# A change to a kernel

A Trainium2 kernel in Tile for eight cores. Each change is traced through the code before it is run; then its result is given, and at the end why.

## The inputs

From the reference program:

~~~python
kernel_name = 'mk_vit_tower_d1_tok_img2048_r4_a6f3b7'
~~~

The reference program's inputs, by name, type and shape, before any split over the cores:

~~~text
x: bfloat16 [16, 192, 64, 2]
L0_tok_log_dt: bfloat16 [192]
L0_tok_B_ri: bfloat16 [192, 64, 2]
L0_tok_inv_A_real: bfloat16 [192, 64]
L0_tok_A_imag: bfloat16 [192, 64]
L0_attn_weight_qkv: bfloat16 [3072, 512]
L0_attn_weight_proj: bfloat16 [512, 2048]
L0_ffn_router_weight: bfloat16 [64, 512]
L0_ffn_router_bias: bfloat16 [64]
L0_ffn_expert_bias: bfloat16 [64, 512]
~~~

## The kernel

This version passes the check below.

~~~python
import math
from contextlib import ExitStack
import ml_dtypes
import numpy as np
from concourse import mybir
from concourse.libnrt import PhysicalAddress
from concourse.replica_groups import get_dma_mask_from_physical, logical_to_physical_core_id
from concourse.kernels.custom_comms.mesh import tile_mesh_alltoall_device, tile_mesh_allgather_device
F32 = mybir.dt.float32
I32 = mybir.dt.int32
I16 = mybir.dt.int16
BF16 = mybir.dt.bfloat16
ACT = mybir.ActivationFunctionType
ALU = mybir.AluOpType
AX = mybir.AxisListType
NCORE = 8
B, H, N, L = 16, 192, 64, 512
HL = H // NCORE
CB = B // NCORE
TOK = CB * H
NA = L // 128
NH, NKV, D = 16, 4, 128
E_ = 64
GROUPS = [list(range(8))]
TWO_PI = 2.0 * math.pi
SIN_SCALE = TWO_PI * (1.0 - 1e-6) / 65536.0
NEG = -1.0e30
EPS = 1e-5
def input_shard_spec():
    ax = ("core_a", "core_b", "hbm")
    return {
        "x": (None, ax, None, None),
        "L0_tok_log_dt": (ax,),
        "L0_tok_B_ri": (ax, None, None),
        "L0_tok_inv_A_real": (ax, None),
        "L0_tok_A_imag": (ax, None),
        "L0_attn_weight_qkv": (ax, None),
        "L0_attn_weight_proj": (None, ax),
    }
NW = HL * 128
NG = 2 * HL * NA
B1, B0 = 8, 16
HM = 16
NM = HM * (B1 + B0)
ND = (HL - HM) * 128
KF, KR = 100, 56
MAGIC = 12582912.0
MAGIC_TURN = MAGIC * 65536.0
def _route(arm):
    rank = arm.logical % NCORE
    phys = [logical_to_physical_core_id(arm.logical - rank + r, arm.node_id_4) for r in range(NCORE)]
    masks = [get_dma_mask_from_physical(p, phys[0]) for p in phys]
    return rank, PhysicalAddress.from_phys(phys[0], node_id=arm.node_id_4), masks
def _tables():
    bf = ml_dtypes.bfloat16
    df = np.zeros((KF, NW + NG), np.float32)
    dr = np.zeros((KR, NM + NG + ND), np.float32)
    for h in range(HL):
        for piece in range(3):
            row = 32 * piece + h
            df[row, NG + h * 128 : NG + (h + 1) * 128] = np.arange(128) - 64
            for g in range(2):
                o = g * HL * NA + h * NA
                df[row, o : o + NA] = 128.0 * np.arange(NA) + 64
        for piece in range(2):
            row = 32 * piece + h
            if h < HM:
                dr[row, h * B1 : (h + 1) * B1] = B0 * np.arange(B1)
                o = HM * B1 + h * B0
                dr[row, o : o + B0] = np.arange(B0)
            else:
                o = NM + NG + (h - HM) * 128
                dr[row, o : o + 128] = np.arange(128)
            for g in range(2):
                o = g * HL * NA + h * NA
                dr[row, NM + o : NM + o + NA] = 128.0 * np.arange(NA)
    df[96, NG:] = 1.0
    df[97, : HL * NA] = 1.0
    df[98, HL * NA : NG] = 1.0
    df[99, NG:] = 1.0
    off = np.zeros((128, 128), np.float32)
    q = 16384.0
    off[96, 0::2] = q
    off[97, 0::2], off[97, 1::2] = q, -q
    off[98, :] = 2 * q
    off[99] = MAGIC
    swap = np.zeros((128, 128), np.float32)
    swap[np.arange(128), np.arange(128) ^ 1] = 1.0
    ident = np.eye(128, dtype=np.float32)
    i = np.arange(128)
    mask0 = np.where(i[None, :] <= i[:, None], 0.0, NEG)
    mask1 = np.where(np.arange(64)[None, :] <= (i % 64)[:, None], 0.0, NEG)
    consts = np.concatenate([ident, off, swap, mask0, mask1], axis=1)
    return df.astype(bf), dr.astype(bf), consts.astype(bf)
def kernel(tc, ins, outs):
    nc = tc.nc
    out = outs[0]
    df_np, dr_np, consts_np = _tables()
    df_d = nc.inline_tensor(df_np)
    dr_d = nc.inline_tensor(dr_np)
    consts_d = nc.inline_tensor(consts_np)
    x, log_dt, B_ri = ins["x"], ins["L0_tok_log_dt"], ins["L0_tok_B_ri"]
    invA, A_im = ins["L0_tok_inv_A_real"], ins["L0_tok_A_imag"]
    wqkv, wproj = ins["L0_attn_weight_qkv"], ins["L0_attn_weight_proj"]
    wr, rb, eb = ins["L0_ffn_router_weight"], ins["L0_ffn_router_bias"], ins["L0_ffn_expert_bias"]
    V, G, A, T = nc.vector, nc.gpsimd, nc.scalar, nc.tensor
    with ExitStack() as st:
        const = st.enter_context(tc.tile_pool(name="const", bufs=1))
        big = st.enter_context(tc.tile_pool(name="big", bufs=1))
        psum = st.enter_context(tc.psum_pool(name="psum", bufs=1))
        ssm_cm = tc.tile_pool(name="ssm", bufs=1)
        ssm = ssm_cm.__enter__()
        def ps(shape, dt, tag, name):
            return psum.tile(shape, dt, tag=tag, bufs={"q": 2, "s": 4, "t": 1, "o": 1}[tag], name=name)
        aim_b = ssm.tile([HL, N], BF16, name="aim_b")
        inv_b = ssm.tile([HL, N], BF16, name="inv_b")
        ldt_b = ssm.tile([HL, 1], BF16, name="ldt_b")
        bri = ssm.tile([HL, N, 2], BF16, name="bri")
        cst = const.tile([128, 576], BF16, name="cst")
        df = ssm.tile([KF, NW + NG], BF16, name="df")
        dr = ssm.tile([KR, NM + NG + ND], BF16, name="dr")
        xin = ssm.tile([128, 3, N * 2], BF16, name="xin")
        wq_nat = ssm.tile([128, 3, 512], BF16, name="wq_nat")
        wp_nat = const.tile([128, 4, 256], BF16, name="wp_nat")
        wr_nat = const.tile([E_, 512], BF16, name="wr_nat")
        rb_t = const.tile([1, E_], BF16, name="rb_t")
        eb_t = const.tile([E_, 512], BF16, name="eb_t")
        nc.sync.dma_start(out=inv_b[:], in_=invA[:, :])
        A.dma_start(out=ldt_b[:], in_=log_dt[:].unsqueeze(1))
        nc.sync.dma_start(out=aim_b[:], in_=A_im[:, :])
        A.dma_start(out=cst[:, 0:256], in_=consts_d[:, 0:256])
        nc.sync.dma_start(out=wr_nat[:], in_=wr[:, :])
        nc.sync.dma_start(out=wq_nat[:], in_=wqkv[:, :].rearrange("(j p) f -> p j f", p=128))
        nc.sync.dma_start(out=dr[:], in_=dr_d[:, :])
        A.dma_start(out=bri[:], in_=B_ri[:, :, :])
        nc.sync.dma_start(out=df[:, 0:1216], in_=df_d[:, 0:1216])
        nc.sync.dma_start(
            out=xin[:],
            in_=x[:, :, :, :].rearrange("c h n r -> (c h) (n r)").rearrange("(j p) f -> p j f", p=128),
        )
        nc.sync.dma_start(out=df[:, 1216:], in_=df_d[:, 1216:])
        nc.sync.dma_start(out=cst[:, 256:], in_=consts_d[:, 256:])
        nc.sync.dma_start(out=wp_nat[:], in_=wproj[:, :].rearrange("(m p) e -> p m e", p=128))
        nc.sync.dma_start(out=rb_t[:], in_=rb[:].unsqueeze(0))
        nc.sync.dma_start(out=eb_t[:], in_=eb[:, :])
        ident = cst[:, 0:128]
        swap = cst[:, 256:384]
        mask0 = cst[:, 384:512]
        mask1 = cst[:, 512:576]
        epst = const.tile([128, 1], F32, name="epst")
        G.memset(epst[:], EPS)
        lr = ssm.tile([KR, 128], BF16, name="lr")
        G.memset(lr[:], 0.0)
        onesd = const.tile([128, 128], BF16, name="onesd")
        G.memset(onesd[:], 1.0 / L)
        ones = const.tile([1, 128], BF16, name="ones")
        G.memset(ones[:], 1.0)
        order = tc.manual_schedule(
            engines={mybir.EngineType.PE, mybir.EngineType.DVE, mybir.EngineType.Activation, mybir.EngineType.Pool}
        )
        order.__enter__()
        warm = ssm.tile([1, 1], F32, name="warm")
        A.activation(warm[:], epst[0:1], ACT.Exp)
        P2 = [HL, N, 2]
        def flat(t):
            return t.rearrange("h n r -> h (n r)")
        def two(ap):
            return ap.unsqueeze(2).broadcast_to(P2)
        dt = ssm.tile([HL, 1], F32, name="dt")
        A.activation(dt[:], ldt_b[:], ACT.Exp)
        eA = ssm.tile(P2, F32, name="eA")
        A.activation(eA[:], two(inv_b[:]), ACT.Exp)
        wrm = const.tile([E_, 1], F32, name="wrm")
        wrc = const.tile([E_, 512], BF16, name="wrc")
        A.activation(wrc[:], wr_nat[:], ACT.Copy, scale=-1.0 / L, accum_out=wrm[:])
        A.activation(wrc[:], wr_nat[:], ACT.Identity, bias=wrm[:])
        wsq = ssm.tile([128, 3], F32, name="wsq")
        wq_c = ssm.tile([128, 3, 512], BF16, name="wq_c")
        A.activation(wq_c[:, 0], wq_nat[:, 0], ACT.Copy, scale=1.0 / L, accum_out=wsq[:, 0:1])
        par = ssm.tile([HL, 5, N, 2], BF16, name="par")
        V.tensor_copy(par[:, 0], ldt_b[:].unsqueeze(2).broadcast_to(P2))
        V.tensor_copy(par[:, 1], two(inv_b[:]))
        V.tensor_copy(par[:, 2, :, 0], aim_b[:])
        V.tensor_scalar(par[:, 2, :, 1], aim_b[:], -1.0, None, op0=ALU.mult)
        lf = ssm.tile([128, 128], BF16, name="lf")
        V.tensor_copy(lf[:], cst[:, 128:256])
        f, fr, re = (ssm.tile(P2, F32, name=n) for n in ("f", "fr", "re"))
        V.tensor_scalar(re[:], eA[:], dt[:], -1.0, op0=ALU.mult, op1=ALU.mult)
        V.tensor_scalar(f[:], two(aim_b[:]), dt[:], 65536.0 / TWO_PI, op0=ALU.mult, op1=ALU.mult)
        rrem = ssm.tile(P2, F32, name="rrem")
        G.tensor_copy(lr[0:HL], flat(re[:]))
        G.tensor_tensor(flat(rrem[:]), flat(re[:]), lr[0:HL], op=ALU.subtract)
        G.tensor_copy(lr[32 : 32 + HL], flat(rrem[:]))
        G.tensor_copy(par[:, 3], two(bri[:, :, 0]))
        G.tensor_copy(par[:, 4, :, 0], bri[:, :, 1])
        G.tensor_scalar(par[:, 4, :, 1], bri[:, :, 1], -1.0, 1.0, op0=ALU.mult, op1=ALU.mult)
        V.tensor_scalar(fr[:], f[:], MAGIC_TURN, MAGIC_TURN, op0=ALU.add, op1=ALU.subtract)
        V.tensor_tensor(fr[:], f[:], fr[:], op=ALU.subtract)
        rem = fr
        for piece in range(3):
            view = lf[32 * piece : 32 * piece + HL, :]
            V.tensor_copy(view, flat(rem[:]))
            if piece < 2:
                nxt = ssm.tile(P2, F32, name=f"rem{piece}")
                V.tensor_tensor(flat(nxt[:]), flat(rem[:]), view, op=ALU.subtract)
                rem = nxt
        prT = ps([128, 5, HL], BF16, "o", "prT")
        for j in range(5):
            T.transpose(prT[:, j], flat(par[:, j]), ident[:HL, :HL])
        wrT = const.tile([128, NA, E_], BF16, name="wrT")
        tp = ps([128, NA, E_], BF16, "t", "tp3")
        for a in range(NA):
            T.transpose(tp[:, a, :], wrc[:, a * 128 : (a + 1) * 128], ident[:E_, :E_])
        def small(name, k=1, dtp=F32):
            return ssm.tile([128, k, HL] if k > 1 else [128, HL], dtp, name=name)
        dtT, eAT, pT = small("dtT"), small("eAT"), small("pT", 3)
        A.activation(dtT[:], prT[:, 0], ACT.Exp)
        A.activation(eAT[:], prT[:, 1], ACT.Exp)
        V.tensor_copy(pT[:], prT[:, 2:5])
        aimT, bT = pT[:, 0], pT[:, 1:3]
        yi = small("yi", 2, I32)
        reT = small("reT")
        V.tensor_tensor(reT[:], eAT[:], dtT[:], op=ALU.mult)
        V.scalar_tensor_tensor(yi[:, 0], aimT, 65536.0 / TWO_PI, dtT[:], op0=ALU.mult, op1=ALU.mult)
        V.scalar_tensor_tensor(yi[:, 1], aimT, 32768.0 / TWO_PI, dtT[:], op0=ALU.mult, op1=ALU.mult)
        th = small("th")
        A.activation(th[:], reT[:], ACT.Tanh, scale=-0.5)
        den, a2 = small("den"), small("a2")
        G.tensor_tensor(den[:], eAT[:], eAT[:], op=ALU.mult)
        G.tensor_tensor(a2[:], aimT, aimT, op=ALU.mult)
        G.tensor_tensor(den[:], den[:], a2[:], op=ALU.add)
        V.tensor_copy(wrT[:], tp[:])
        mm = ssm.tile([128, NM], F32, name="mm")
        gmag = ssm.tile([128, NG], F32, name="gmag")
        mag = ssm.tile([128, HL, B1, B0], BF16, name="mag")
        magf = mag[:].rearrange("p h b c -> p (h b c)")
        for o, n, dst in (
            (0, NM, mm[:]),
            (NM, NG, gmag[:]),
            (NM + NG, 512, magf[:, HM * 128 : HM * 128 + 512]),
            (NM + NG + 512, 512, magf[:, HM * 128 + 512 :]),
        ):
            pr = ps([128, 512], F32, "q", "pr")
            T.matmul(pr[:, :n], lr[:], dr[:, o : o + n], start=True, stop=True)
            A.activation(dst, pr[:, :n], ACT.Exp)
        m1 = mm[:, 0 : HM * B1].rearrange("p (h b) -> p h b", h=HM)
        m0 = mm[:, HM * B1 :].rearrange("p (h b) -> p h b", h=HM)
        for i in range(4):
            hs = slice(4 * i, 4 * i + 4)
            G.tensor_tensor(
                mag[:, hs],
                m1[:, hs].unsqueeze(3).broadcast_to([128, 4, B1, B0]),
                m0[:, hs].unsqueeze(2).broadcast_to([128, 4, B1, B0]),
                op=ALU.mult,
            )
        def low16(ap):
            return ap.bitcast(I16)[..., ::2]
        sn = ssm.tile([128, NW], BF16, name="sn")
        wst = ssm.tile([128, NW], BF16, name="wst")
        def phase(o, n):
            pf = ps([128, 512], F32, "s", "pf")
            T.matmul(pf[:, :n], lf[0:KF, :], df[:, o : o + n], start=True, stop=True)
            return pf
        pfs = {}
        def sine(i):
            pf = pfs.pop(i)
            A.activation(sn[:, i * 512 : (i + 1) * 512], low16(pf[:]), ACT.Sin, scale=SIN_SCALE)
        def weight(eng, i):
            s = slice(i * 512, (i + 1) * 512)
            eng.tensor_tensor(wst[:, s], magf[:, s], sn[:, s], op=ALU.mult)
        V.tensor_reduce(wsq[:, 1:3], wq_nat[:, 1:3], axis=AX.X, op=ALU.add)
        V.tensor_scalar(wsq[:, 1:3], wsq[:, 1:3], 1.0 / L, None, op0=ALU.mult)
        for j in range(3):
            V.tensor_scalar(wq_c[:, j], wq_nat[:, j], wsq[:, j : j + 1], None, op0=ALU.subtract)
        pfg = phase(0, NG)
        ti = ssm.tile([128, NG], I32, name="ti")
        V.tensor_copy(ti[:], pfg[:, :NG])
        A.preload_act_table(ACT.Sin)
        syh = small("syh", 2)
        A.activation(
            syh[:].rearrange("p k h -> p (k h)"),
            low16(yi[:].rearrange("p k h -> p (k h)")),
            ACT.Sin,
            scale=SIN_SCALE,
        )
        gsin = ssm.tile([128, NG], F32, name="gsin")
        A.activation(gsin[:], low16(ti[:]), ACT.Sin, scale=SIN_SCALE)
        pfs[0] = phase(NG, 512)
        sine(0)
        wq_mine = ssm.tile([128, NA, 384], BF16, name="wq_mine")
        for half in range(2):
            tp = ps([128, 2, 512], BF16, "to"[half], "tp")
            for k in range(2):
                for j in range(3):
                    a = half * 2 + k
                    T.transpose(tp[:, k, j * 128 : (j + 1) * 128], wq_c[:, j, a * 128 : (a + 1) * 128], ident)
            (A.copy if half else V.tensor_copy)(wq_mine[:, half * 2 : half * 2 + 2], tp[:, :, 0:384])
        wqT = big.tile([128, NCORE, NA, 384], BF16, name="wqT")
        rx = big.tile([128, NCORE, CB, NA, HL], BF16, name="rx")
        rr = big.tile([128, CB, NCORE, HL], BF16, name="rr")
        wpT = big.tile([128, NCORE, 2, 576], BF16, name="wpT")
        xch = tc.collective(replica_groups=GROUPS, shared_outs=[wqT[:], rx[:], rr[:], wpT[:]], sems=4)
        cc = xch.__enter__()
        def send(i, dst, src, **pattern):
            return i, cc.remote_dma_broadcast_einops(dst, src, remote_sem=cc.sems[i], **pattern)
        def receive(i, inc, dst):
            cc.wait_inc(cc.sems[i], inc, acquire=[dst])
        got_wq = send(
            0, wqT[:].rearrange("p r a e -> p r (a e)"), wq_mine[:].rearrange("p a e -> p (a e)"), repeat="R p f -> S p R f"
        )
        for i in (1, 2):
            pfs[i] = phase(NG + i * 512, 512)
        cT = [ssm.tile([128, B, HL], BF16, name=f"cs{r}") for r in range(2)]
        ct = ps([128, 3, 128], BF16, "o", "ct")
        for j in range(3):
            T.transpose(ct[:, j, :], xin[:, j], ident)
        pfs[3] = phase(NG + 3 * 512, 512)
        sine(1)
        A.copy(cT[0][:].rearrange("p c h -> p (c h)"), ct[:].rearrange("p j q -> p (j q)"))
        weight(G, 0)
        weight(G, 1)
        ct1 = ps([128, B, HL], F32, "t", "ct1")
        T.matmul(ct1[:], swap, cT[0][:], start=True, stop=True)
        for i in (4, 5):
            pfs[i] = phase(NG + i * 512, 512)
        sine(2)
        sine(3)
        A.copy(cT[1][:], ct1[:])
        sine(4)
        sine(5)
        A.preload_act_table_set("natural_log_exp_and_others")
        p, s2, t0 = small("p"), small("s2"), small("t0")
        sy, sh = syh[:, 0], syh[:, 1]
        V.tensor_scalar(p[:], th[:], 1.0, None, op0=ALU.add)
        V.scalar_tensor_tensor(den[:], th[:], 1.0, den[:], op0=ALU.subtract, op1=ALU.mult)
        V.reciprocal(den[:], den[:])
        def b2(ap):
            return ap.unsqueeze(1).broadcast_to([128, 2, HL])
        e1 = small("e1", 2)
        ma, mb, pp, bb, qq = small("ma", 2), small("mb", 2), small("pp", 2), small("bb", 2), small("qq", 2)
        V.scalar_tensor_tensor(bb[:], bT, 2.0, b2(den[:]), op0=ALU.mult, op1=ALU.mult)
        V.scalar_tensor_tensor(s2[:], sh, 2.0, sh, op0=ALU.mult, op1=ALU.mult)
        V.tensor_tensor(e1[:, 1], p[:], sy, op=ALU.mult)
        V.tensor_tensor(t0[:], s2[:], p[:], op=ALU.mult)
        gs = ssm.tile([128, 2, HL, NA], F32, name="gs")
        V.tensor_tensor(gs[:].rearrange("p g h a -> p (g h a)"), gmag[:], gsin[:], op=ALU.mult)
        V.scalar_tensor_tensor(e1[:, 0], th[:], 2.0, t0[:], op0=ALU.mult, op1=ALU.subtract)
        V.tensor_tensor(ma[:], e1[:], b2(eAT[:]), op=ALU.mult)
        V.tensor_tensor(mb[:], e1[:], b2(aimT), op=ALU.mult)
        V.tensor_tensor(pp[:, 0], ma[:, 0], mb[:, 1], op=ALU.subtract)
        V.tensor_tensor(pp[:, 1], mb[:, 0], ma[:, 1], op=ALU.add)
        V.tensor_tensor(ma[:], pp[:], b2(bb[:, 0]), op=ALU.mult)
        V.tensor_tensor(mb[:], pp[:], b2(bb[:, 1]), op=ALU.mult)
        V.tensor_tensor(qq[:, 0], ma[:, 0], mb[:, 1], op=ALU.subtract)
        V.tensor_tensor(qq[:, 1], mb[:, 0], ma[:, 1], op=ALU.add)
        xr = ssm.tile([128, 2, HL, NA], F32, name="xr")
        xi = ssm.tile([128, 2, HL, NA], F32, name="xi")
        g12 = ssm.tile([128, 2, HL, NA], F32, name="g12")
        for dst, k in ((xr, 0), (xi, 1)):
            V.tensor_tensor(
                dst[:],
                gs[:],
                qq[:, k].unsqueeze(1).unsqueeze(3).broadcast_to([128, 2, HL, NA]),
                op=ALU.mult,
            )
        V.tensor_tensor(g12[:, 0], xr[:, 0], xi[:, 1], op=ALU.add)
        V.tensor_tensor(g12[:, 1], xr[:, 1], xi[:, 0], op=ALU.subtract)
        u = ssm.tile([128, 2, HL, NA, B], BF16, name="u")
        def outer(eng, hg, r):
            hs = slice(hg * 8, hg * 8 + 8)
            cv = cT[r][:, :, hs].rearrange("p c h -> p h c").unsqueeze(2).broadcast_to([128, 8, NA, B])
            gv = g12[:, r, hs].unsqueeze(3).broadcast_to([128, 8, NA, B])
            eng.tensor_tensor(u[:, r, hs], cv, gv, op=ALU.mult)
        snd_h = big.tile([128, B, NA, HL], BF16, name="snd_h")
        snd_r = big.tile([128, B, HL], BF16, name="snd_r")
        sq = ssm.tile([128, 3, B, NA, 8], BF16, name="sq")
        def ssm_heads(hg):
            kp = ps([128, 8, NA, B], F32, "s", "kp")
            for h8 in range(8):
                h = hg * 8 + h8
                for r in range(2):
                    T.matmul(
                        kp[:, h8].rearrange("p a c -> p (a c)"),
                        wst[:, h * 128 : (h + 1) * 128],
                        u[:, r, h].rearrange("p a c -> p (a c)"),
                        start=r == 0,
                        stop=r == 1,
                    )
            hv = snd_h[:, :, :, hg * 8 : hg * 8 + 8]
            A.copy(hv.rearrange("p c a h -> p a c h"), kp[:].rearrange("p h a c -> p a c h"))
            return hv
        def norm_sums(hg, src, k, stt, o):
            for a in range(NA):
                T.matmul(
                    stt[:, k, :, o : o + 8], onesd[:], src[:, :, a],
                    start=a == 0, stop=a == NA - 1, skip_group_check=True,
                )
        def norm_scale(stt, hs):
            n = hs.stop - hs.start
            m2, var = (ssm.tile([128, B, n], F32, name=f"{k}{n}") for k in ("m2", "var"))
            A.activation(m2[:], stt[:, 0], ACT.Square)
            V.tensor_tensor(var[:], stt[:, 1], m2[:], op=ALU.subtract)
            A.activation(var[:], var[:], ACT.Ln, bias=epst[:])
            A.activation(snd_r[:, :, hs], var[:], ACT.Exp, scale=-0.5)
        outer(V, 0, 0)
        outer(G, 0, 1)
        outer(G, 2, 0)
        weight(G, 5)
        weight(V, 2)
        outer(V, 1, 0)
        outer(V, 1, 1)
        weight(V, 3)
        h0 = ssm_heads(0)
        weight(V, 4)
        outer(V, 2, 1)
        h1 = ssm_heads(1)
        sttA = ps([128, 2, B, 16], F32, "q", "sttA")
        sttB = ps([128, 2, B, 8], F32, "o", "sttB")
        norm_sums(0, h0, 0, sttA, 0)
        h2 = ssm_heads(2)
        for hg, hv in enumerate((h0, h1, h2)):
            V.tensor_tensor(sq[:, hg], hv, hv, op=ALU.mult)
        norm_sums(0, sq[:, 0], 1, sttA, 0)
        norm_sums(1, h1, 0, sttA, 8)
        norm_sums(1, sq[:, 1], 1, sttA, 8)
        norm_sums(2, h2, 0, sttB, 0)
        norm_sums(2, sq[:, 2], 1, sttB, 0)
        got_x = send(
            1, rx[:].rearrange("p s c a h -> p s (c a h)"), snd_h[:].rearrange("p (s c) a h -> p s (c a h)", c=CB),
            rearrange="R P S F -> S P R F",
        )
        pb, p1s = [[], []], []
        for i in range(2):
            for c in range(CB):
                t = const.tile([128, 4, 64], BF16, name=f"pb{c}{i}")
                G.memset(t[:], 0.0)
                pb[c].append(t)
        for g in range(NKV):
            t = const.tile([128, 2, CB, 192], BF16, name=f"p1_{g}")
            G.memset(t[:, :, 1, 0:64], 0.0)
            p1s.append(t)
        receive(*got_wq, wqT[:])
        norm_scale(sttA, slice(0, 16))
        norm_scale(sttB, slice(16, 24))
        got_r = send(2, rr[:], snd_r[:], rearrange="R p (S c) h -> S p c R h")
        receive(*got_x, rx[:])
        receive(*got_r, rr[:])
        wp_mine = big.tile([128, 2, 576], BF16, name="wp_mine")
        tp = ps([128, 2, 512], BF16, "t", "tp2")
        for k in range(2):
            for m in range(4):
                T.transpose(tp[:, k, m * 128 : (m + 1) * 128], wp_nat[:, m, k * 128 : (k + 1) * 128], ident)
        V.tensor_copy(wp_mine[:, :, 0:512], tp[:])
        rp = ps([128, 2, E_], F32, "s", "rp")
        for k in range(2):
            for m in range(4):
                T.matmul(rp[:, k], wp_nat[:, m, k * 128 : (k + 1) * 128], wrT[:, m], start=m == 0, stop=m == 3)
        A.copy(wp_mine[:, :, 512:576], rp[:])
        rbp = ps([128, E_], F32, "s", "rbp")
        T.matmul(rbp[:], ones[:], rb_t[:], start=True, stop=True)
        rbb = const.tile([128, E_], F32, name="rbb")
        A.copy(rbb[:], rbp[:])
        ssm_cm.__exit__(None, None, None)
        sb = st.enter_context(tc.tile_pool(name="sb", bufs=2, reuse_waits="tile"))
        xT = big.tile([128, NA, TOK], BF16, name="xT")
        rk = rr[:].rearrange("p c r h -> p c (r h)")
        rlo, rhi = rk[:, :, 0:128], rk[:, :, 128:192]
        rq = const.tile([128, 3], F32, name="rq")
        rhc = const.tile([1, CB, 64], BF16, name="rhc")
        def by_token(dst, src):
            for o, n, c, r, h in ((0, 192, 0, 0, 0), (256, 120, 1, 0, 0), (376, 8, 1, 5, 0), (192, 16, 1, 5, 8), (208, 48, 1, 6, 0)):
                if n < HL:
                    G.tensor_copy(dst[:, :, o : o + n], src[:, r, c, :, h : h + n])
                else:
                    G.tensor_copy(
                        dst[:, :, o : o + n].rearrange("p a (r h) -> p a r h", h=HL),
                        src[:, r : r + n // HL, c].rearrange("p r a h -> p a r h"),
                    )
        scale = 1.0 / math.sqrt(D)
        oT = big.tile([128, NH, TOK], BF16, name="oT")
        vs = []
        def project_v():
            for t in range(3):
                vp = ps([128, NKV, D], F32, "q", "vp")
                for a in range(NA):
                    T.matmul(vp[:], xT[:, a, t * 128 : (t + 1) * 128], wqT[:, 1::2, a, 256:384], start=a == 0, stop=a == NA - 1)
                vt = const.tile([128, NKV, D], BF16, name=f"v{t}")
                A.mul(vt[:], vp[:], rq[:, t : t + 1])
                vs.append(vt)
        qkv = []
        for g in range(NKV):
            q0 = const.tile([128, 4, CB, 128], BF16, name=f"q0_{g}")
            q1 = const.tile([128, CB, 4, 64], BF16, name=f"q1_{g}")
            kt = const.tile([128, TOK], BF16, name=f"kt_{g}")
            qkv.append((q0, q1, kt))
        def project(g, i):
            q0, q1, kt = qkv[g]
            blk = g * 6 + i
            pp = ps([128, TOK], F32, "q", "qkp")
            for a in range(NA):
                T.matmul(
                    pp[:].rearrange("p (c r h) -> p c r h", c=CB, r=NCORE),
                    wqT[:, blk // 3, a, (blk % 3) * 128 : (blk % 3 + 1) * 128],
                    rx[:, :, :, a].rearrange("p r c h -> p c r h"),
                    start=a == 0,
                    stop=a == NA - 1,
                )
            v = pp[:].rearrange("p (c s) -> p c s", c=CB)
            lo, hi = v[:, :, 0:128], v[:, :, 128:192]
            if i == 4:
                V.scalar_tensor_tensor(
                    kt[:].rearrange("p (k s) -> p k s", k=3)[:, 0:3:2], lo, scale, rlo, op0=ALU.mult, op1=ALU.mult
                )
                V.scalar_tensor_tensor(
                    kt[:, 128:256].rearrange("p (c s) -> p c s", c=CB), hi, scale, rhi, op0=ALU.mult, op1=ALU.mult
                )
            elif g == 0 and i < 3:
                eng = V.tensor_copy if i % 2 else A.copy
                eng(q0[:, i], lo)
                eng(q1[:, :, i], hi)
            elif i % 2:
                V.tensor_tensor(q0[:, i], lo, rlo, op=ALU.mult)
                V.tensor_tensor(q1[:, :, i], hi, rhi, op=ALU.mult)
            else:
                A.copy(q0[:, i], lo)
                A.copy(q1[:, :, i], hi)
                G.tensor_tensor(q0[:, i], q0[:, i], rlo, op=ALU.mult)
                G.tensor_tensor(q1[:, :, i], q1[:, :, i], rhi, op=ALU.mult)
        class Soft:
            def __init__(self, g, c):
                self.g, self.c = g, c
                self.nm = sb.tile([128, 6], F32, tag="nm", bufs=4, name="nm")
                self.ss = sb.tile([128, 6], F32, tag="ss", bufs=4, name="ss")
                self.rs = sb.tile([128, 6], F32, tag="rs6", bufs=4, name="rs6")
                self.p0 = sb.tile([128, 4, 128], BF16, tag="p0", bufs=4, name="p0")
            def scores0(self):
                q0, _, kt = qkv[self.g]
                ko = self.c * 192 + (0 if self.c == 0 else 64)
                s0 = self.s0 = ps([128, 4, 128], F32, "s", "s0")
                T.matmul(s0[:], ident, mask0.unsqueeze(1).broadcast_to([128, 4, 128]), start=True, stop=False)
                for i in range(4):
                    T.matmul(s0[:, i], q0[:, i, self.c], kt[:, ko : ko + 128], start=False, stop=i == 3)
                V.tensor_reduce(self.nm[:, 0:4], s0[:], axis=AX.X, op=ALU.max, negate=True)
            def scores1(self):
                _, q1, kt = qkv[self.g]
                c = self.c
                mo = 128 if c == 0 else 0
                s1_ = self.s1 = ps([128, 2, 192], F32, "s", "s1_")
                T.matmul(
                    s1_[:, :, mo : mo + 64], ident, mask1.unsqueeze(1).broadcast_to([128, 2, 64]),
                    start=True, stop=False, skip_group_check=True,
                )
                for i in range(2):
                    T.matmul(
                        s1_[:, i], q1[:, c, 2 * i : 2 * i + 2].rearrange("p i s -> p (i s)"), kt[:, c * 192 : c * 192 + 192],
                        start=False, stop=i == 1, skip_group_check=True,
                    )
                V.tensor_reduce(self.nm[:, 4:6], s1_[:], axis=AX.X, op=ALU.max, negate=True)
            def exps0(self):
                for i in range(4):
                    A.activation(
                        self.p0[:, i], self.s0[:, i], ACT.Exp, bias=self.nm[:, i : i + 1], accum_out=self.ss[:, i : i + 1]
                    )
            def exps1(self):
                for i in range(2):
                    A.activation(
                        p1s[self.g][:, i, self.c], self.s1[:, i], ACT.Exp,
                        bias=self.nm[:, 4 + i : 5 + i], accum_out=self.ss[:, 4 + i : 5 + i],
                    )
            def scale0(self):
                p0, rs = self.p0, self.rs
                V.reciprocal(rs[:, 0:4], self.ss[:, 0:4])
                for i in range(4):
                    if i < 3:
                        V.tensor_scalar(p0[:, i], p0[:, i], rs[:, i : i + 1], None, op0=ALU.mult)
                    else:
                        G.tensor_scalar(p0[:, i], p0[:, i], rs[:, i : i + 1], 1.0, op0=ALU.mult, op1=ALU.mult)
            def scale1(self):
                p1, rs, c = p1s[self.g], self.rs, self.c
                V.reciprocal(rs[:, 4:6], self.ss[:, 4:6])
                V.tensor_scalar(p1[:, 0, c], p1[:, 0, c], rs[:, 4:5], None, op0=ALU.mult)
                G.tensor_scalar(p1[:, 1, c], p1[:, 1, c], rs[:, 5:6], 1.0, op0=ALU.mult, op1=ALU.mult)
        def transposed(sm, between=lambda: None):
            g, c = sm.g, sm.c
            p0, p1f = sm.p0, p1s[g][:].rearrange("p i c t -> p i (c t)")
            pt = ps([128, 1024], BF16, "t", "pt")
            for i in range(4):
                T.transpose(pt[:, i * 128 : (i + 1) * 128], p0[:, i], ident)
            ko = 0 if c == 0 else 256
            for i in range(2):
                T.transpose(pt[:, 512 + i * 128 : 640 + i * 128], p1f[:, i, ko : ko + 128], ident)
            for i in range(2):
                T.transpose(pt[:, 768 + i * 128 : 896 + i * 128], p1f[:, i, 128:256], ident)
            pts = sb.tile([128, 768], BF16, tag="pts", bufs=3, name="pts")
            V.tensor_copy(pts[:], pt[:, 0:768])
            between()
            rows = slice(64 * c, 64 * c + 64)
            A.copy(pb[c][g % 2][rows], pt[rows, 768:1024].rearrange("p (i s) -> p i s", i=4))
            return pts
        def values(g, c, pts):
            og = oT[:, 4 * g : 4 * g + 4]
            op = ps([128, 4, 128], F32, "o", "op")
            T.matmul(op[:].rearrange("p i s -> p (i s)"), vs[2 * c][:, g], pts[:, 0:512], start=True, stop=True)
            A.copy(og[:, :, 256 * c : 256 * c + 128], op[:])
            op1 = ps([128, 4, 64], F32, "t", "op1")
            T.matmul(op1[:], vs[1][:, g], pb[c][g % 2][:], start=True, stop=False)
            T.matmul(op1[:], vs[2 * c][:, g], pts[:, 512:768].rearrange("p (i s) -> p i s", i=4), start=False, stop=True)
            V.tensor_copy(og[:, :, 128 + 64 * c : 192 + 64 * c], op1[:])
        every_all = wqT[:].rearrange("p r a e -> p (r a e)").rearrange("p (t r l) -> p t r l", t=3, r=NCORE)
        to0 = tc.collective(replica_groups=GROUPS, shared_outs=[wqT[:]], sems=3)
        lgs, accs = {}, {}
        def proj(t, heads, first=False):
            ts = slice(t * 128, (t + 1) * 128)
            if first:
                lgs[t] = ps([128, E_], F32, "s" if t == 1 else "q", "lg")
                if t < 2:
                    accs[t] = [(ps([128, 512], F32, "s" if t else "q", "acc"), 0, 512)]
                else:
                    accs[t] = [(ps([128, 256], F32, "s", f"acc{o}"), o, 256) for o in (0, 256)]
                for a in range(NA):
                    T.matmul(lgs[t][:], xT[:, a, ts], wrT[:, a], start=a == 0, stop=False, skip_group_check=True)
                    for acc, o, n in accs[t]:
                        if o <= a * 128 < o + n:
                            T.matmul(acc[:, a * 128 - o : (a + 1) * 128 - o], xT[:, a, ts], ident, start=a * 128 == o, stop=False)
            def logits(k):
                T.matmul(
                    lgs[t][:], oT[:, k, ts], wpT[:, k // 2, k % 2, 512:576], start=False, stop=k == NH - 1, skip_group_check=True
                )
            def rows(k, part):
                acc, o, n = part
                T.matmul(acc[:], oT[:, k, ts], wpT[:, k // 2, k % 2, o : o + n], start=False, stop=k == NH - 1)
            if len(accs[t]) == 1:
                for k in heads:
                    rows(k, accs[t][0])
                    logits(k)
            else:
                for part in accs[t]:
                    for k in heads:
                        rows(k, part)
                    if part is accs[t][0]:
                        for k in heads:
                            logits(k)
        def ffn(t):
            parts, lg = accs[t], lgs[t]
            w = lambda shape, name, dtp=F32: sb.tile(shape, dtp, tag=name, name=name)
            st6, mv, rs = w([128, 2, 6], "st6"), w([128, 2], "mv"), w([128, 1], "rs")
            for i, (acc, o, n) in enumerate(parts):
                V.bn_stats(st6[:, i], acc[:])
            V.bn_aggr(mv[:], st6[:, 0 : len(parts)])
            A.activation(rs[:], mv[:, 1:2], ACT.Ln, bias=epst[:])
            A.activation(rs[:], rs[:], ACT.Exp, scale=-0.5)
            yield
            lo, t8 = w([128, E_], "lo"), w([128, 8], "t8")
            V.scalar_tensor_tensor(lo[:], lg[:], rs[:], rbb[:], op0=ALU.mult, op1=ALU.add)
            V.max(t8[:], lo[:])
            nmx, e, z, e8, sk = w([128, 1], "nmx"), w([128, E_], "e"), w([128, 1], "z"), w([128, 8], "e8"), w([128, 1], "sk")
            V.tensor_scalar(nmx[:], t8[:, 0:1], -1.0, None, op0=ALU.mult)
            A.activation(e[:], lo[:], ACT.Exp, bias=nmx[:], accum_out=z[:])
            A.activation(e8[:], t8[:], ACT.Exp, bias=nmx[:], accum_out=sk[:])
            mr = w([128, E_], "mr")
            V.match_replace(mr[:], t8[:], lo[:], -3.0e38)
            yield
            rz, rsS, al, be = (w([128, 1], n) for n in ("rz", "rsS", "al", "be"))
            wf = w([128, E_], "wf", BF16)
            V.scalar_tensor_tensor(wf[:], mr[:], -2.9e38, e[:], op0=ALU.is_lt, op1=ALU.mult)
            V.reciprocal(rz[:], z[:])
            V.scalar_tensor_tensor(rsS[:], sk[:], rz[:], rs[:], op0=ALU.mult, op1=ALU.mult)
            yield
            wp_ = ps([E_, 128], BF16, "t", "wp_")
            T.transpose(wp_[:], wf[:], ident)
            wT = w([E_, 128], "wT", BF16)
            V.tensor_copy(wT[:], wp_[:])
            pe = ps([128, 512], F32, "o", "pe")
            T.matmul(pe[:], wT[:], eb_t[:], start=True, stop=True)
            V.tensor_scalar(al[:], rsS[:], 1.0, None, op0=ALU.add)
            V.scalar_tensor_tensor(be[:], rsS[:], -1.0, mv[:, 0:1], op0=ALU.mult, op1=ALU.mult)
            base = w([128, 512], "base")
            for acc, o, n in parts:
                A.activation(base[:, o : o + n], acc[:], ACT.Identity, scale=al[:], bias=be[:])
            yield
            mine = sb.tile([128, 512], BF16, tag="mine", bufs=3, name="mine")
            V.scalar_tensor_tensor(mine[:], pe[:], rz[:], base[:], op0=ALU.mult, op1=ALU.add)
            every = every_all[:, t]
            for arm in tc.SwitchCoreId([mybir.EngineType.Pool]):
                rank, pa, masks = _route(arm)
                if rank == 0:
                    if t == 0:
                        link.wait_entry_barrier(synchronizes=[wqT[:]])
                    link.wait_inc(link.sems[t], sum(m.bit_count() for m in masks[1:]), acquire=[every])
                else:
                    link.remote_dma(
                        every[:, rank], mine[:], remote_sem=link.sems[t],
                        pid=pa.pnc, routing_id=pa.rid, dma_engine_mask=masks[rank],
                    )
            ov = out[:, :, :].rearrange("(r c) h l -> c h r l", c=CB)
            for src, rs_ in ((mine[:].unsqueeze(1), slice(0, 1)), (every[:, 1:], slice(1, NCORE))):
                if t == 0:
                    nc.sync.dma_start(out=ov[0, 0:128, rs_], in_=src)
                elif t == 2:
                    nc.sync.dma_start(out=ov[1, 0:128, rs_], in_=src)
                else:
                    nc.sync.dma_start(out=ov[0, 128:192, rs_], in_=src[0:64])
                    nc.sync.dma_start(out=ov[1, 128:192, rs_], in_=src[64:128])
        def drain(gen):
            for _ in gen:
                pass
        for i in (0, 1, 2, 3, 4):
            project(0, i)
        q0, q1, _ = qkv[0]
        V.tensor_tensor(q0[:, 0:3], q0[:, 0:3], rlo.unsqueeze(1).broadcast_to([128, 3, CB, 128]), op=ALU.mult)
        V.tensor_tensor(q1[:, :, 0:3], q1[:, :, 0:3], rhi.unsqueeze(2).broadcast_to([128, CB, 3, 64]), op=ALU.mult)
        by_token(xT, rx)
        got_wp = send(
            3, wpT[:].rearrange("p r k e -> p r (k e)"), wp_mine[:].rearrange("p k e -> p (k e)"), repeat="R p f -> S p R f"
        )
        receive(*got_wp, wpT[:])
        xch.__exit__(None, None, None)
        A.copy(rhc[:], rhi[0:1])
        rqp = ps([128, 3], F32, "o", "rqp")
        for i, m in enumerate((rlo[0:1, 0], rhc[:].rearrange("p c s -> p (c s)"), rlo[0:1, 1])):
            T.matmul(rqp[:, i : i + 1], m, ones[0:1, 0:1], start=True, stop=True)
        A.copy(rq[:], rqp[:])
        def heads(t, a, b):
            return lambda: proj(t, range(a, b), first=a == 0)
        fill = [(lambda g=g, i=i: project(g, i)) for g in range(1, NKV) for i in (4, 0, 1, 2, 3)]
        fill += [heads(t, a, a + 3) for t in range(2) for a in (0, 3, 6, 9)]
        counts = [(3, 1), (1, 1), (2, 1), (1, 1), (2, 1), (1, 1), (1, 1), (2, 1)]
        def take(n):
            for _ in range(n):
                fill.pop(0)()
        units = [(g, c) for g in range(NKV) for c in range(CB)]
        sms = [Soft(*units[n]) for n in range(2)]
        sms[0].scores0()
        sms[0].scores1()
        sms[0].exps0()
        sms[0].exps1()
        take(2)
        sms[1].scores0()
        sms[1].scores1()
        for n, (g, c) in enumerate(units):
            last = n == len(units) - 1
            sm = sms[n]
            sm.scale0()
            sm.scale1()
            if n == 0:
                take(counts[n][0])
                project_v()
            if not last:
                sms[n + 1].exps0()
            if n:
                take(counts[n][0])
            if last:
                proj(0, range(12, 16))
                f0, f1, f2 = ffn(0), ffn(1), ffn(2)
            pts = transposed(sm)
            if not last:
                sms[n + 1].exps1()
            if n + 2 < len(units):
                sms.append(Soft(*units[n + 2]))
                sms[-1].scores0()
                sms[-1].scores1()
            if last:
                link = to0.__enter__()
                next(f0)
            take(counts[n][1])
            values(g, c, pts)
        next(f0)
        proj(1, range(12, 16))
        proj(2, range(0, 4), first=True)
        next(f0)
        next(f0)
        proj(2, range(4, 8))
        next(f1)
        next(f1)
        drain(f0)
        proj(2, range(8, 12))
        next(f1)
        proj(2, range(12, 16))
        next(f1)
        next(f2)
        drain(f1)
        drain(f2)
        to0.__exit__(None, None, None)
        order.__exit__(None, None, None)
~~~

## The check

Each version is built for the chip and then run in the instruction-level simulator with its race detector on. The run must end, and the outputs must be finite and agree with the reference within bounds. A version can fail by a data race, a semaphore race, a deadlock, NaN or inf, wrong values, a read of memory that it has not written, or a refusal by the build. The simulator fills memory that was never written with NaN and refuses most reads of bytes that still belong to an earlier tile. Tile gives a tile its slot at its first write; tiles of one tag take their slots in the order in which the code first writes them, while other ready work may be reordered; a deadlock over slots is found when the kernel is built.

## Change 1, to the kernel above

~~~diff
--- before.py
+++ after.py
@@ -204,7 +204,32 @@
                 nxt = ssm.tile(P2, F32, name=f"rem{piece}")
                 V.tensor_tensor(flat(nxt[:]), flat(rem[:]), view, op=ALU.subtract)
                 rem = nxt
-        prT = ps([128, 5, HL], BF16, "o", "prT")
+        wqT = big.tile([128, 3, NCORE, NA, 128], BF16, name="wqT")
+        rx = big.tile([128, NCORE, CB, NA, HL], BF16, name="rx")
+        rr = big.tile([128, CB, NCORE, HL], BF16, name="rr")
+        wpT = big.tile([128, NCORE, 2, 576], BF16, name="wpT")
+        xch = tc.collective(replica_groups=GROUPS, shared_outs=[wqT[:], rx[:], rr[:], wpT[:]], sems=6)
+        cc = xch.__enter__()
+        def send(i, dst, src, **pattern):
+            return i, cc.remote_dma_broadcast_einops(dst, src, remote_sem=cc.sems[i], **pattern)
+        def receive(i, inc, dst):
+            cc.wait_inc(cc.sems[i], inc, acquire=[dst])
+        wq_mine = ssm.tile([128, 3, NA, 128], BF16, name="wq_mine")
+        tps, got_wq = {}, []
+        def wq_turn(j):
+            tps[j] = ps([128, NA, 128], BF16, "oto"[j], "tp")
+            for a in range(NA):
+                T.transpose(tps[j][:, a], wq_c[:, j, a * 128 : (a + 1) * 128], ident)
+        def wq_send(j):
+            got_wq.append(
+                send(
+                    3 + j, wqT[:, j].rearrange("p r a e -> p r (a e)"), wq_mine[:, j].rearrange("p a e -> p (a e)"),
+                    repeat="R p f -> S p R f",
+                )
+            )
+        def centre(j):
+            V.tensor_scalar(wq_c[:, j], wq_nat[:, j], wsq[:, j : j + 1], None, op0=ALU.subtract)
+        prT = ps([128, 5, HL], BF16, "s", "prT")
         for j in range(5):
             T.transpose(prT[:, j], flat(par[:, j]), ident[:HL, :HL])
         wrT = const.tile([128, NA, E_], BF16, name="wrT")
@@ -213,6 +238,8 @@
             T.transpose(tp[:, a, :], wrc[:, a * 128 : (a + 1) * 128], ident[:E_, :E_])
         def small(name, k=1, dtp=F32):
             return ssm.tile([128, k, HL] if k > 1 else [128, HL], dtp, name=name)
+        centre(0)
+        wq_turn(0)
         dtT, eAT, pT = small("dtT"), small("eAT"), small("pT", 3)
         A.activation(dtT[:], prT[:, 0], ACT.Exp)
         A.activation(eAT[:], prT[:, 1], ACT.Exp)
@@ -229,6 +256,7 @@
         G.tensor_tensor(den[:], eAT[:], eAT[:], op=ALU.mult)
         G.tensor_tensor(a2[:], aimT, aimT, op=ALU.mult)
         G.tensor_tensor(den[:], den[:], a2[:], op=ALU.add)
+        V.tensor_copy(wq_mine[:, 0], tps[0][:])
         V.tensor_copy(wrT[:], tp[:])
         mm = ssm.tile([128, NM], F32, name="mm")
         gmag = ssm.tile([128, NG], F32, name="gmag")
@@ -245,7 +273,7 @@
             A.activation(dst, pr[:, :n], ACT.Exp)
         m1 = mm[:, 0 : HM * B1].rearrange("p (h b) -> p h b", h=HM)
         m0 = mm[:, HM * B1 :].rearrange("p (h b) -> p h b", h=HM)
-        for i in range(4):
+        def mag_outer(i):
             hs = slice(4 * i, 4 * i + 4)
             G.tensor_tensor(
                 mag[:, hs],
@@ -253,6 +281,10 @@
                 m0[:, hs].unsqueeze(2).broadcast_to([128, 4, B1, B0]),
                 op=ALU.mult,
             )
+        mag_outer(0)
+        wq_send(0)
+        mag_outer(1)
+        mag_outer(2)
         def low16(ap):
             return ap.bitcast(I16)[..., ::2]
         sn = ssm.tile([128, NW], BF16, name="sn")
@@ -270,9 +302,10 @@
             eng.tensor_tensor(wst[:, s], magf[:, s], sn[:, s], op=ALU.mult)
         V.tensor_reduce(wsq[:, 1:3], wq_nat[:, 1:3], axis=AX.X, op=ALU.add)
         V.tensor_scalar(wsq[:, 1:3], wsq[:, 1:3], 1.0 / L, None, op0=ALU.mult)
-        for j in range(3):
-            V.tensor_scalar(wq_c[:, j], wq_nat[:, j], wsq[:, j : j + 1], None, op0=ALU.subtract)
+        centre(1)
+        centre(2)
         pfg = phase(0, NG)
+        wq_turn(1)
         ti = ssm.tile([128, NG], I32, name="ti")
         V.tensor_copy(ti[:], pfg[:, :NG])
         A.preload_act_table(ACT.Sin)
@@ -286,32 +319,17 @@
         gsin = ssm.tile([128, NG], F32, name="gsin")
         A.activation(gsin[:], low16(ti[:]), ACT.Sin, scale=SIN_SCALE)
         pfs[0] = phase(NG, 512)
+        wq_turn(2)
+        V.tensor_copy(wq_mine[:, 1], tps[1][:])
+        wq_send(1)
+        mag_outer(3)
         sine(0)
-        wq_mine = ssm.tile([128, NA, 384], BF16, name="wq_mine")
-        for half in range(2):
-            tp = ps([128, 2, 512], BF16, "to"[half], "tp")
-            for k in range(2):
-                for j in range(3):
-                    a = half * 2 + k
-                    T.transpose(tp[:, k, j * 128 : (j + 1) * 128], wq_c[:, j, a * 128 : (a + 1) * 128], ident)
-            (A.copy if half else V.tensor_copy)(wq_mine[:, half * 2 : half * 2 + 2], tp[:, :, 0:384])
-        wqT = big.tile([128, NCORE, NA, 384], BF16, name="wqT")
-        rx = big.tile([128, NCORE, CB, NA, HL], BF16, name="rx")
-        rr = big.tile([128, CB, NCORE, HL], BF16, name="rr")
-        wpT = big.tile([128, NCORE, 2, 576], BF16, name="wpT")
-        xch = tc.collective(replica_groups=GROUPS, shared_outs=[wqT[:], rx[:], rr[:], wpT[:]], sems=4)
-        cc = xch.__enter__()
-        def send(i, dst, src, **pattern):
-            return i, cc.remote_dma_broadcast_einops(dst, src, remote_sem=cc.sems[i], **pattern)
-        def receive(i, inc, dst):
-            cc.wait_inc(cc.sems[i], inc, acquire=[dst])
-        got_wq = send(
-            0, wqT[:].rearrange("p r a e -> p r (a e)"), wq_mine[:].rearrange("p a e -> p (a e)"), repeat="R p f -> S p R f"
-        )
+        A.copy(wq_mine[:, 2], tps[2][:])
+        wq_send(2)
         for i in (1, 2):
             pfs[i] = phase(NG + i * 512, 512)
         cT = [ssm.tile([128, B, HL], BF16, name=f"cs{r}") for r in range(2)]
-        ct = ps([128, 3, 128], BF16, "o", "ct")
+        ct = ps([128, 3, 128], BF16, "t", "ct")
         for j in range(3):
             T.transpose(ct[:, j, :], xin[:, j], ident)
         pfs[3] = phase(NG + 3 * 512, 512)
@@ -319,7 +337,7 @@
         A.copy(cT[0][:].rearrange("p c h -> p (c h)"), ct[:].rearrange("p j q -> p (j q)"))
         weight(G, 0)
         weight(G, 1)
-        ct1 = ps([128, B, HL], F32, "t", "ct1")
+        ct1 = ps([128, B, HL], F32, "o", "ct1")
         T.matmul(ct1[:], swap, cT[0][:], start=True, stop=True)
         for i in (4, 5):
             pfs[i] = phase(NG + i * 512, 512)
@@ -395,13 +413,13 @@
                     stt[:, k, :, o : o + 8], onesd[:], src[:, :, a],
                     start=a == 0, stop=a == NA - 1, skip_group_check=True,
                 )
-        def norm_scale(stt, hs):
-            n = hs.stop - hs.start
-            m2, var = (ssm.tile([128, B, n], F32, name=f"{k}{n}") for k in ("m2", "var"))
-            A.activation(m2[:], stt[:, 0], ACT.Square)
-            V.tensor_tensor(var[:], stt[:, 1], m2[:], op=ALU.subtract)
+        def norm_scale():
+            m2, var = (ssm.tile([128, B, HL], F32, name=k) for k in ("m2", "var"))
+            for stt, hs in ((sttA, slice(0, 16)), (sttB, slice(16, 24))):
+                A.activation(m2[:, :, hs], stt[:, 0], ACT.Square)
+                V.tensor_tensor(var[:, :, hs], stt[:, 1], m2[:, :, hs], op=ALU.subtract)
             A.activation(var[:], var[:], ACT.Ln, bias=epst[:])
-            A.activation(snd_r[:, :, hs], var[:], ACT.Exp, scale=-0.5)
+            A.activation(snd_r[:], var[:], ACT.Exp, scale=-0.5)
         outer(V, 0, 0)
         outer(G, 0, 1)
         outer(G, 2, 0)
@@ -439,9 +457,9 @@
             t = const.tile([128, 2, CB, 192], BF16, name=f"p1_{g}")
             G.memset(t[:, :, 1, 0:64], 0.0)
             p1s.append(t)
-        receive(*got_wq, wqT[:])
-        norm_scale(sttA, slice(0, 16))
-        norm_scale(sttB, slice(16, 24))
+        for j in range(3):
+            receive(*got_wq[j], wqT[:, j])
+        norm_scale()
         got_r = send(2, rr[:], snd_r[:], rearrange="R p (S c) h -> S p c R h")
         receive(*got_x, rx[:])
         receive(*got_r, rr[:])
@@ -483,7 +501,7 @@
             for t in range(3):
                 vp = ps([128, NKV, D], F32, "q", "vp")
                 for a in range(NA):
-                    T.matmul(vp[:], xT[:, a, t * 128 : (t + 1) * 128], wqT[:, 1::2, a, 256:384], start=a == 0, stop=a == NA - 1)
+                    T.matmul(vp[:], xT[:, a, t * 128 : (t + 1) * 128], wqT[:, 2, 1::2, a], start=a == 0, stop=a == NA - 1)
                 vt = const.tile([128, NKV, D], BF16, name=f"v{t}")
                 A.mul(vt[:], vp[:], rq[:, t : t + 1])
                 vs.append(vt)
@@ -500,7 +518,7 @@
             for a in range(NA):
                 T.matmul(
                     pp[:].rearrange("p (c r h) -> p c r h", c=CB, r=NCORE),
-                    wqT[:, blk // 3, a, (blk % 3) * 128 : (blk % 3 + 1) * 128],
+                    wqT[:, blk % 3, blk // 3, a],
                     rx[:, :, :, a].rearrange("p r c h -> p c r h"),
                     start=a == 0,
                     stop=a == NA - 1,
@@ -606,7 +624,7 @@
             T.matmul(op1[:], vs[1][:, g], pb[c][g % 2][:], start=True, stop=False)
             T.matmul(op1[:], vs[2 * c][:, g], pts[:, 512:768].rearrange("p (i s) -> p i s", i=4), start=False, stop=True)
             V.tensor_copy(og[:, :, 128 + 64 * c : 192 + 64 * c], op1[:])
-        every_all = wqT[:].rearrange("p r a e -> p (r a e)").rearrange("p (t r l) -> p t r l", t=3, r=NCORE)
+        every_all = wqT[:].rearrange("p j r a e -> p (j r a e)").rearrange("p (t r l) -> p t r l", t=3, r=NCORE)
         to0 = tc.collective(replica_groups=GROUPS, shared_outs=[wqT[:]], sems=3)
         lgs, accs = {}, {}
         def proj(t, heads, first=False):
@@ -704,11 +722,13 @@
         def drain(gen):
             for _ in gen:
                 pass
-        for i in (0, 1, 2, 3, 4):
+        for i in (0, 1, 2):
             project(0, i)
         q0, q1, _ = qkv[0]
         V.tensor_tensor(q0[:, 0:3], q0[:, 0:3], rlo.unsqueeze(1).broadcast_to([128, 3, CB, 128]), op=ALU.mult)
         V.tensor_tensor(q1[:, :, 0:3], q1[:, :, 0:3], rhi.unsqueeze(2).broadcast_to([128, CB, 3, 64]), op=ALU.mult)
+        project(0, 3)
+        project(0, 4)
         by_token(xT, rx)
         got_wp = send(
             3, wpT[:].rearrange("p r k e -> p r (k e)"), wp_mine[:].rearrange("p k e -> p (k e)"), repeat="R p f -> S p R f"
~~~

### Trace

1. Hunks in order.
 - Hunk 1: `wqT` becomes `[128, 3, NCORE, NA, 128]`. `wqT`, `rx`, `rr`, `wpT`, the collective (now `sems=6`), `send` and `receive` move ahead of `prT`. `wq_mine` becomes `[128, 3, NA, 128]` in `ssm`. `wq_turn`, `wq_send` and `centre` are new. `prT` moves from tag "o" to "s".
 - Hunks 2-3: `centre(0)` and `wq_turn(0)` run early, and `wq_mine[:, 0]` is copied on V before `wrT`.
 - Hunks 4-6: the `mag_outer` loop is split, with `wq_send(0)` after trip 0; `centre(1)`, `centre(2)` and `wq_turn(1)` follow.
 - Hunk 7: `wq_turn(2)`, the remaining copies, and sends 1 and 2 replace the single exchange; `ct` goes to "t".
 - Hunk 8: `ct1` goes to "o".
 - Hunks 9-10: `norm_scale` is merged; three receives replace one.
 - Hunks 11-13: `wqT` indices in `project_v`, `project` and `every_all`.
 - Hunk 14: `project(0, 3)` and `project(0, 4)` move behind the two V multiplies.

2. Space. `wqT` is 3·8·4·128 = 12288 elements, as before (8·4·384). `wq_mine` is 1536 elements both times. Old `m2`/`var` took 16·16 + 16·8 = 384 fp32 each; new ones take 16·24 = 384. No growth.

3. PSUM tag "s", four slots. First writes on PE: `prT`, `pfg`, pf0, pf1, then pf2 needs a slot back. `prT` is read by the two A exps and by `V.tensor_copy(pT[:], prT[:, 2:5])`, all early, so pf2 proceeds. pf3 needs `pfg` released by the V copy to `ti`; pf4 needs `sine(0)`; pf5 needs `sine(1)`. On A, `sine(0)` and `sine(1)` need only pf0 and pf1, plus the `wq_mine[:, 2]` copy between them. That copy needs `wq_turn(2)`, which PE issues before pf1. No cycle.

4. Tags "o" and "t", one slot each. "o": tps[0], tps[2], `ct1`, `sttB`, `rqp`. "t": `tp3`, tps[1], `ct`, `tp2`. tps[1] waits for `V.tensor_copy(wrT[:], tp[:])`. Does that copy wait for anything later on PE? V reaches it after `wq_mine[:, 0]` is copied, which needs `wq_turn(0)`, earlier on PE. The name `tp` still means `tp3`, because `wq_turn` binds only `tps[j]`. tps[2] waits for the V read of tps[0]. `ct` waits for the V read of tps[1], which follows `ti`, which needs `pfg`, earlier on PE. `ct1` waits for `A.copy(wq_mine[:, 2], tps[2][:])` and for cT[0]; A issues both in that order. Each tps is 4·128·2 = 1024 bytes, inside a bank. All waits go backwards.

5. Who writes `wq_c` before the transposes? `wq_c[:, 0]` and `wsq[:, 0:1]` come from the A activation with `accum_out`, before any of this. `centre(0)` on V then overwrites `wq_c[:, 0]` from `wq_nat`. `centre(1)` and `centre(2)` stand after the reduce and the multiply by 1/L that fill `wsq[:, 1:3]`. Data are present for each `wq_turn(j)`.

6. Pool order. After the `den` ops: `mag_outer(0)`, send 0, `mag_outer(1)`, `mag_outer(2)`, send 1, `mag_outer(3)`, send 2, then the weights. Send 0 waits for V's first copy. Send 1 waits for V's second, behind `ti`, which depends on PE and the exps but not on later Pool work. Send 2 waits for A behind `sine(0)`. `weight(G, 0)` needs heads 0-3 (trip 0) and `weight(G, 1)` heads 4-7 (trip 1); `weight(V, 3)` needs heads 12-15, written by `mag_outer(3)`, earlier in the program. No circular wait.

7. Semaphores. `send(3 + j, ...)` uses 3, 4 and 5; `snd_h` uses 1; `snd_r` uses 2; and the untouched `got_wp = send(3, wpT...)` uses 3. So semaphore 3 serves both `wq` block 0 and `wp`, while 0 is idle. Can a `wp` increment from a quick core satisfy another core's wait for `wq` block 0? Take cores A and B. A sends `wp` on Pool after `receive(*got_r, rr[:])`, which counts the increments of every core, B's among them. B issues `send(2, ...)` after `receive(*got_wq[0], wqT[:, 0])` in Pool program order, which `manual_schedule` keeps for Pool. B's first wait on semaphore 3 has therefore ended before B's r send, before A's r wait, and before A's `wp` increments. The first wait sees only `wq` increments.

8. The second wait on semaphore 3. The Trainium skill's DMA page warns that two DMAs in flight sharing a semaphore let a count be filled by the wrong transfer. Here the first transfer's full count, from all cores, has been consumed on B before any `wp` increment can reach B, so the two are never in flight together. Whether `wait_inc` counts on from the earlier wait is not printed; its name and its argument, an increment, fit a running total. If it instead compared with the bare `inc`, the `wp` wait would pass early. That code is left out, so this stays a residual risk. The index 5 is within `sems=6`.

9. Data layout. Row e of a core's 384 is j·128 + e'. Old block `blk // 3, a, (blk % 3)*128` becomes `wqT[:, blk % 3, blk // 3, a]`. First, blk 0: j 0, core 0. Middle, blk 10: j 1, core 3. Last used in `project`, blk 22: j 1, core 7. For V, old 256:384 on cores 1::2 is j = 2, giving `[128, 4, 128]` against `vp` `[128, 4, 128]`. The transpose `tps[j][:, a]` holds feature chunk a by rows of j, matching `p a e`. All agree.

10. Receives and readers. Block j is acquired on `wqT[:, j]`; the three slices together cover the tile, so every `project` read is behind a wait. `every_all` flattens `p j r a e` to 12288 and cuts 3·8·512, so `every_all[:, t]` lies exactly on `wqT[:, t]`. The reuse goes through `to0`, whose entry barrier synchronises all of `wqT`, entered after the last `project`.

11. `norm_scale`: both Squares write disjoint head ranges of `m2`, both subtractions disjoint ranges of `var`; Ln then reads all 24 heads. `snd_r[:]` is written whole before send 2. `sttA` ("q") and `sttB` ("o") are released here, before `qkp` and `rqp` need them.

12. `project(0, 3)` and `project(0, 4)` after the multiplies: the multiplies touch `q0[:, 0:3]` and `q1[:, :, 0:3]`, while i = 3 writes index 3 with its own factor and i = 4 writes `kt`. The "q" slots for i = 2, 3 and 4 are freed by A or V reads earlier in order. `scores0` comes later.

13. Weighing. Tags, slots, layouts and engine orders close. The riskiest change is the double use of semaphore 3; the r exchange, sent after the `wq` wait and received before the `wp` send, orders the two uses on all cores. What remains is how an unprinted `wait_inc` and the detector treat a reused semaphore; were that to fail, a semaphore race would be the form. The forecast is a pass.

Verdict before the run: it passes the check (chance of passing: 66 in 100).

### Result

The version failed with a semaphore race.

~~~text
concourse.bass_interp.WorkerRaceCondition: Worker process crashed during simulation: 1 (exit code 1), 3 (exit code 1), 4 (exit code 1), 5 (exit code 1), 6 (exit code 1), 7 (exit code 1)
Worker 1 raised bass_rust.SemaphoreRace: core 0 (I-563) increments semaphore 104:collective_3_88 from 16 to 18 and is ordered neither after PE (I-8140)'s wait for it >= 16 nor after core 7 (I-250) (incremented it to 2), core 4 (I-250) (incremented it to 4), core 3 (I-250) (incremented it to 6), core 6 (I-250) (incremented it to 8), core 2 (I-250) (incremented it to 10), core 0 (I-250) (incremented it to 12), core 5 (I-250) (incremented it to 14), core 1 (I-250) (incremented it to 16), which that wait counted: on hardware it may land first and be what that wait saw instead.
(The other workers' errors are in this exception's `raised`, and on stderr.)
~~~

## Trying a fix

Worker 1's message names a ninth increment, by core 0 (I-563), from 16 to 18. Eight I-250 increments had reached 16, two from each core. The named semaphore is likely `cc.sems[3]`: `wq_send(0)` uses `3 + j` with j = 0, and the unchanged `wpT` send also uses 3. Step 7 takes `receive(*got_wq[0], wqT[:, 0])` for a Pool wait. It only declares a count; the count is first awaited by the PE read in `project(0, 0)`, likely I-8140. The r send does not wait for that read, so a peer's `wp` increment is ordered neither after the wait nor after all the increments it counted. The `3 + j` numbering set this off. Unless every increment that a wait does not count is ordered after that wait or after all the increments it counted, each transfer needs its own semaphore. Moving `wpT` to idle slot 0 supplies that without a blocking wait; slots 1, 2, 4 and 5 have one use each.

~~~diff
--- before.py
+++ after.py
@@ -732,5 +732,5 @@
         by_token(xT, rx)
         got_wp = send(
-            3, wpT[:].rearrange("p r k e -> p r (k e)"), wp_mine[:].rearrange("p k e -> p (k e)"), repeat="R p f -> S p R f"
+            0, wpT[:].rearrange("p r k e -> p r (k e)"), wp_mine[:].rearrange("p k e -> p (k e)"), repeat="R p f -> S p R f"
         )
         receive(*got_wp, wpT[:])
~~~

The six slots now carry one transfer each: 0 `wpT`, 1 `rx`, 2 `rr`, and 3, 4, 5 the three `wqT` blocks. Each gains 16 from eight pushes, and no later increment can replace one that a reader counted. `sems=6` already includes slot 0, so the semaphore count, space and engine order stay the same. The remaining risk is a second fault in the later reuse of `wqT` by `to0` or in the values, which the early stop may have hidden. Chance of passing: 92 in 100.

The patched version passed the check.

The run confirms that separate semaphores clear the reported race and that no second fault was behind it in the simulator; the patched version was not run on a chip. The patch cures the fault. A slot of its own is not required of every transfer: slot 3 could be shared if each `wp` increment were ordered after the first wait, or after all the increments which that wait counted. The patch adds no wait, gives up no overlap and keeps every part of the change, and slots 0 to 5 now carry one transfer each, so no other printed place needs mending.

## Why change 1 failed

The deciding rule comes from the message: an increment that is ordered neither after a wait nor after the increments which that wait counted may be what the wait saw. Before the change `wq` had slot 0 and `wp` slot 3. The message allows an early landing on hardware, but no run shows one, and nothing printed shows a wrong result on a chip.

The trace in hindsight. Step 7 found the right pair and then closed it wrongly. From "B issues `send(2, ...)` after `receive(*got_wq[0], wqT[:, 0])` in Pool program order" it took "B's first wait on semaphore 3 has therefore ended". It also took A's `receive(*got_r, rr[:])` to hold the `wp` send.

The code to follow was who reads those buffers. `rlo` and `rhi` are read by V, in the two multiplies after `project(0, 2)` and then in `project(0, 3)` and `project(0, 4)`, and by Pool not before the `wp` send. The one Pool read of a received buffer ahead of that send is `by_token(xT, rx)`. It waits for every core's `snd_h`, but a peer sends `snd_h` without waiting for its own `wqT`.

Step 8 inherits the error: "the two are never in flight together" does not follow, and its doubt about a bare `inc` is beside the point. Step 13 repeats the closure.

To carry over. When a change splits an exchange and gives the parts new semaphore indices, list every send on each index. Where two share one, find the engine that really waits for the first count, and check that a chain of reads and sends orders every core's second send, the waiting core's own included, after that wait, or after all the increments that it counts.
